# A change to a kernel

A Trainium2 kernel in Tile. Each change is traced through the code before it is run; then its result is given, and at the end why.

## The inputs

From the reference program:

~~~python
kernel_name = 'mk_decoder_postln_d2_seqx_r4_07ccd0'
~~~

The reference program's inputs, by name, type and shape:

~~~text
x: float32 [16, 128, 256]
ctx_1024: float32 [16, 128, 256]
mask_Bx1x1xS2_if1: int32 [16, 1, 1, 128]
L0_attn_c_attn_w: float32 [768, 256]
L0_attn_c_attn_b: float32 [768]
L0_attn_q2l_w: float32 [32, 16]
L0_attn_q2l_b: float32 [32]
L0_attn_kv2l_w: float32 [32, 16]
L0_attn_kv2l_b: float32 [32]
L0_attn_l2o_w: float32 [16, 32]
L0_attn_l2o_b: float32 [16]
L0_attn_wqk_w: float32 [32, 32]
L0_attn_wqk_b: float32 [32]
L0_attn_cproj_w: float32 [256, 256]
L0_attn_cproj_b: float32 [256]
L0_xattn_Wq: float32 [256, 256]
L0_xattn_bq: float32 [256]
L0_xattn_Wk: float32 [256, 256]
L0_xattn_bk: float32 [256]
L0_xattn_Wv: float32 [256, 256]
L0_xattn_bv: float32 [256]
L0_xattn_ln_gamma: float32 [256]
L0_xattn_ln_beta: float32 [256]
L0_ffn_w_gate: float32 [704, 256]
L0_ffn_w_up: float32 [704, 256]
L0_ffn_w_down: float32 [256, 704]
L1_attn_w_attn: float32 [512, 256]
L1_attn_b_attn: float32 [512]
L1_attn_w_k2: float32 [256, 256]
L1_attn_b_k2: float32 [256]
L1_attn_w_proj: float32 [256, 256]
L1_attn_b_proj: float32 [256]
L1_xattn_Wq: float32 [256, 256]
L1_xattn_bq: float32 [256]
L1_xattn_Wk: float32 [256, 256]
L1_xattn_bk: float32 [256]
L1_xattn_Wv: float32 [256, 256]
L1_xattn_bv: float32 [256]
L1_xattn_Wo: float32 [256, 256]
L1_xattn_bo: float32 [256]
L1_xattn_W1: float32 [256, 1024]
L1_xattn_b1: float32 [1024]
L1_xattn_W2: float32 [1024, 256]
L1_xattn_b2: float32 [256]
L1_xattn_g1: float32 [256]
L1_xattn_be1: float32 [256]
L1_xattn_g2: float32 [256]
L1_xattn_be2: float32 [256]
L1_ffn_weight: float32 [256, 256]
L1_ffn_bias: float32 [256]
~~~

## The kernel

This version passes the check below. Parts that the changes do not touch are left out, as marked.

~~~python
from contextlib import ExitStack
import concourse.bass as bass
import concourse.tile as tile
from concourse import mybir
from concourse._compat import with_exitstack
F32 = mybir.dt.float32
BF16 = mybir.dt.bfloat16
I32 = mybir.dt.int32
U32 = mybir.dt.uint32
AF = mybir.ActivationFunctionType
ALU = mybir.AluOpType
AX = mybir.AxisListType
B, T, D, H, HD, LAT = 16, 128, 256, 16, 16, 32
P = 128
NS = 6
W3 = 3 * 4
VW = HD + 1
FF = 704
NFC = 6
HID = 1024
EPS = 1e-5
COLS = [
    ("qkv", 6), ("x0q", 2), ("a1q", 4), ("a1k", 4), ("a1k2", 4), ("x1q", 4), ("x1k", 4), ("b1", 8),
# ... lines 24 to 30 left out
BIASES = [
    ("qkv", 0, 0, 512), ("x0q", 0, 128, 256), ("a1qk", 0, 256, 512), ("a1k2", 0, 384, 256), ("x1q", 2, 384, 256),
# ... lines 33 to 38 left out
    at, out = 0, {}
# ... lines 40 to 45 left out
ARRAYS = [
    ("xT", (P, 2, B * T)), ("x", (B, T, D)), ("ctxT", (P, 2, B * T)), ("mask", (1, B * T)),
# ... lines 48 to 51 left out
    ("w_x0q", (P, 2, D)), ("w_x0kv", (P, 2, 2 * D)),
# ... lines 53 to 58 left out
class Clock:
    def __init__(self):
        self.free = dict(PE=0.0, V=0.0, S=0.0, GP=0.0, Q=1.0)
# ... lines 62 to 67 stand in the diff
        return max((self.wrote.get(self.key(i), ("", 0.0))[1] + 0.06 for i in ins), default=0.0) - begin
    @staticmethod
    def key(ap):
        t = getattr(ap, "tensor", None)
        return getattr(t, "name", None) if t is not None else getattr(ap, "name", None)
    def run(self, eng, out, ins, cost, after=0.0):
        at = self.free[eng]
        k = self.key(out)
        for by, when in (self.wrote.get(k, (eng, 0.0)), self.read.get(k, (eng, 0.0))):
            at = max(at, when + 0.06 if by != eng else 0.0)
        for i in ins:
            by, when = self.wrote.get(self.key(i), (eng, 0.0))
            at = max(at, when + 0.06 if by != eng or eng == "GP" else 0.0)
        end = at + cost
        self.free[eng] = end
        for i in ins:
            self.read[self.key(i)] = max((eng, end), self.read.get(self.key(i), (eng, 0.0)), key=lambda t: t[1])
        self.wrote[k] = (eng, end + after)
        self.last = max(self.last, end + after)
# ... lines 87 to 92 stand in the diff
    n = 1
    for s in ap.shape[1:]:
        n *= s
    return n
class Timed:
    def __init__(self, clock, name, engine):
        self._c, self._n, self._e = clock, name, engine
        self.engine = engine.engine
        self.filler = None
    def fill(self, out, ins):
        bank = self._c.fresh.pop(Clock.key(out), None)
        if bank is None or self.filler is None:
# ... lines 105 to 107 left out
        for _ in range(int(0.7 * self._c.wait(out, ins) / cost)):
            self._c.run("PE", bank, (), cost, 0.17)
            self._e.matmul(bank, lhsT=lhsT, rhs=rhs, start=True, stop=True)
    def _cost(self, op, out, ins, silu=False):
# ... lines 112 to 126 left out
        if self._n == "S":
            cost = 0.175 + n * 0.00081 + 0.09 * columns
            if op == "activation":
                table = "silu" if silu else "exp"
# ... lines 131 to 134 left out
        if self._n == "V":
            if op == "reciprocal":
                return 0.16 + n * 0.0062, 0.0
            if any("ps" in str(Clock.key(i)) for i in ins) or op in ("tensor_reduce", "bn_stats"):
# ... lines 139 to 147 left out
    def __getattr__(self, op):
        f = getattr(self._e, op)
        def call(*args, **kw):
# ... lines 151 to 154 left out
            self._c.run(self._n, aps[0], aps[1:], cost, after)
# ... lines 156 to 158 left out
def decoder_kernel(ctx: ExitStack, tc: tile.TileContext, a: dict, out: bass.AP):
    nc = tc.nc
    clock = Clock()
    V, S, PE, GP = (
        Timed(clock, n, e) for n, e in (("V", nc.vector), ("S", nc.scalar), ("PE", nc.tensor), ("GP", nc.gpsimd))
    )
    const = ctx.enter_context(tc.tile_pool(name="const", bufs=1))
    own = ctx.enter_context(tc.tile_pool(name="own", bufs=1))
    wk = ctx.enter_context(tc.tile_pool(name="wk", bufs=2))
    sm = ctx.enter_context(tc.tile_pool(name="sm", bufs=4))
    ps_s = ctx.enter_context(tc.tile_pool(name="ps_s", bufs=1, space=bass.MemoryType.PSUM))
    ps_p = ctx.enter_context(tc.tile_pool(name="ps_p", bufs=4, space=bass.MemoryType.PSUM))
    turns = {}
    def turn(name, n):
# ... lines 173 to 183 stand in the diff
        return t
    def mine(s, tag, shape, name, dtype=F32):
        return ring(own, f"{tag}{s}", 1, shape, dtype, name)
    w = {}
    def load(name, queue, shape=None, src=None):
        w[name] = const.tile(list(shape or a[name].shape), F32, tag=name, name=name)
        queue.dma_start(out=w[name], in_=a[name] if src is None else src)
        clock.load(w[name], 4 * _cols(w[name]))
    def load_heads(name, at=0, n=H, queue=nc.sync):
        if name not in w:
            w[name] = const.tile([P, 2, a[name].shape[2] // 2], F32, tag=name, name=name)
        src = a[name][:, :, 32 * at : 32 * (at + n)].rearrange("p k (h d) -> p k h d", d=32)
        for kc in range(2):
            queue.dma_start(
                out=w[name][:, kc, HD * at : HD * (at + n)].rearrange("p (h d) -> p h d", d=HD),
                in_=src[:, kc, :, :HD],
            )
            clock.load(w[name], 4 * HD * n, True)
    incoming = {}
    def load_input(b):
        s = b % NS
        t = mine(s, f"x{turn(f'x{s}', 2)}_", [P, 2, P], f"xT_in_{b}")
        nc.sync.dma_start(out=t, in_=a["xT"][:, :, b * T : (b + 1) * T])
        if b < 3:
            clock.load(t, 8 * P)
        else:
            arrives(t)
        incoming[b] = t
    def arrives(t):
        clock.wrote[clock.key(t)] = ("Q", max(clock.free["PE"], clock.free["Q"]) + 2.5)
    def raw(pool, tag, shape, src, queue, **kw):
        t = pool.tile(list(shape), F32, tag=tag, name=f"raw_{tag}", **kw)
        queue.dma_start(out=t, in_=src)
        clock.load(t, 4 * _cols(t))
        return t
    ctx.enter_context(tc.manual_schedule(engines={PE.engine, V.engine, S.engine, GP.engine, nc.sync.engine}))
# ... lines 220 to 226 left out
    raw_v = raw(wk, "e", (P, 2, D), a["w_qkv"][:, :, 2 * D :], nc.scalar, bufs=4)
    brow = own.tile([P, NB - 896], F32, tag="A3", name="brow")
    GP.memset(brow, 0.0)
# ... lines 230 to 234 left out
    clock.load(brow, 4 * 512 * 12 // P, True)
    raw_l2o = raw(own, "C3", (P, 4 * VW), a["w_l2o"], nc.sync)
    load_input(1)
    raws = {"w_gate": [], "w_up": []}
    for name, at, tag, n in (
        ("w_gate", 0, "e", 2), ("w_gate", 2, "A", 2), ("w_gate", 4, "B", 2),
        ("w_up", 0, "C", 2), ("w_up", 2, "D", 2), ("w_up", 4, "t2", 2),
    ):
        src = a[name][:, at : at + n, :]
        if tag in ("e", "t2"):
            t = raw(wk, tag, (P, n, D), src, nc.sync, bufs=4 if tag == "e" else 3)
        else:
            t = raw(own, f"{tag}{NS - 1}", (P, n, D), src, nc.sync)
# ... lines 248 to 251 left out
    for name in ("w_x0kv", "w_x0q", "blk"):
# ... lines 253 to 258 left out
        at = ROW[name]
        return rows[:, at.start - NADD : at.stop - NADD]
    ident = const.tile([P, P], F32, tag="ident", name="ident")
    GP.memset(ident, 0.0)
    GP.affine_select(
        out=ident, in_=ident, compare_op=ALU.not_equal, fill=1.0, base=0, pattern=[[-1, P]], channel_multiplier=1
    )
    unit = const.tile([P, 32], F32, tag="unit", name="unit")
    V.tensor_reduce(unit, ident.rearrange("p (r i) -> p i r", i=32), AX.X, ALU.add)
    later = const.tile([P, 2], F32, tag="later", name="later")
    V.tensor_scalar(later[:, 0:1], unit[:, 0:1], 1.0, None, ALU.subtract)
    V.tensor_tensor(later[:, 1:2], later[:, 0:1], unit[:, 1:2], ALU.add)
# ... lines 271 to 275 left out
    starts = {"qkv": 0, "x0q": COL["x0q"].start, "b1": b1, "b1b": b1 + 4}
    starts.update({(n, o): COL[n].start + o for n in ("a1q", "a1k2", "x1k") for o in range(2)})
    wides = {}
    for i, name in enumerate(starts):
        if i % 2 == 0:
            pair = own.tile([P, 2, P], F32, tag=("v", "y", "yT", "x0_", "x1_")[i // 2] + str(NS - 1), name="wide")
        wides[name] = pair[:, i % 2, :]
    def widen(name):
        at = starts[name]
        columns = cols[:, at : at + 8 : 2] if isinstance(name, tuple) else cols[:, at : at + 4]
        GP.tensor_copy(
# ... lines 287 to 290 left out
    GP.memset(ones3, 1.0)
    ident_b = const.tile([P, P], BF16, tag="ident_b", name="ident_b")
    GP.tensor_copy(ident_b, ident)
    wqk_b = const.tile([P, 1], F32, tag="wqk_b", name="wqk_b")
    GP.tensor_scalar(wqk_b, col("wqk"), LAT**-0.5, None, ALU.mult)
    causal = const.tile([P, 5, 64], BF16, tag="causal", name="causal")
    for i in range(0, 5, 2):
        n = min(2, 5 - i)
        cm = wk.tile([P, 2, 64], F32, tag="bd", name="cm", bufs=1)
        GP.memset(cm, 0.0)
        GP.affine_select(
# ... lines 302 to 304 left out
        GP.tensor_copy(causal[:, i : i + n, :], cm[:, :n, :])
    causal = causal.rearrange("p a b -> p (a b)")
    maxima = [const.tile([P, 4, 32], BF16, tag=f"maxima{i}", name=f"maxima{i}") for i in range(2)]
    for t in maxima:
        GP.memset(t, 0.0)
    spare = list(maxima)
    half = const.tile([P, 1], F32, tag="half", name="half")
    GP.memset(half, -0.5)
    pick = const.tile([P, 4], BF16, tag="pick", name="pick")
    pick_f = const.tile([P, 4], F32, tag="pick_f", name="pick_f")
    V.tensor_reduce(pick_f, unit[:, :W3].rearrange("p (i c) -> p c i", c=4), AX.X, ALU.add)
# ... lines 316 to 318 left out
    for i, term in ((1, -1753088.0), (2, -2560.0)):
        V.scalar_tensor_tensor(terms, unit[:, i : i + 1], term, terms, ALU.mult, ALU.add)
    parity, parity_half = (const.tile([P, 2], F32, tag=n, name=n) for n in ("parity", "parity_half"))
    for o in range(2):
        V.tensor_reduce(
            parity[:, o : o + 1], ident.rearrange("p (g o d) -> p o g d", o=2, d=HD)[:, o], AX.XY, ALU.add
        )
    dense = [const.tile([P, P], F32, tag=f"dense{o}", name=f"dense{o}") for o in range(2)]
    for o, t in enumerate(dense):
        GP.memset(t, 0.0)
        GP.tensor_copy(
            t[:, 64 * o : 64 * o + 64].rearrange("p (r d) -> p r d", d=HD),
            ident.rearrange("p (r d) -> p r d", d=32)[:, :, :HD],
# ... lines 332 to 335 left out
    GP.memset(strict, 1.0)
    GP.affine_select(
        out=strict, in_=strict, compare_op=ALU.is_gt, fill=0.0, base=0, pattern=[[1, P]], channel_multiplier=-1
    )
    GP.tensor_scalar(parity_half, parity, 0.5, None, ALU.mult)
    rows = const.tile([P, NROW - NADD], F32, tag="rows", name="rows")
    nc.gpsimd.dma_start(out=rows, in_=a["rows"][:, NADD:].partition_broadcast(P))
    clock.load(rows, 4 * (NROW - NADD))
    l2o = own.tile([P, H * VW], F32, tag="B3", name="l2o")
    nc.gpsimd.dma_start(out=l2o, in_=a["rows"][:, ROW["l2o"]].partition_broadcast(P))
    clock.load(l2o, 4 * H * VW)
    def psum(pool, tag, shape, name, dtype=F32):
        t = ring(pool, tag, 4, [P, 512], F32, "ps_" + name)
        clock.fresh[Clock.key(t)] = t[:, :]
# ... lines 350 to 358 left out
            v = v.rearrange("p (a b c) -> p a b c", b=shape[1], c=shape[2])
        return v
    def bank(shape, name, dtype=F32):
# ... lines 362 to 369 stand in the diff
            t = work("silu", 1, [P, n], "term", BF16)
            S.copy(t, left)
            to = dst if i == 1 else work("fC", 1, [P, n], "left")
            V.scalar_tensor_tensor(to, t, later[:, i : i + 1], left, ALU.mult, ALU.add)
            left = to
    bts = [
        (at, const.tile([P, n], BF16, tag=f"bt{at}", name=f"bt{at}"))
        for at, n in ((0, P), (P, 3 * P), (4 * P, 3 * P), (7 * P, NB - 7 * P))
    ]
    def bt(at, n):
        first, t = [i for i in bts if i[0] <= at][-1]
        return t[:, at - first : at - first + n]
    def bias_block(p, name, spread):
# ... lines 383 to 385 left out
        else:
            PE.matmul(p, lhsT=wides[name], rhs=ident, start=True, stop=True)
    def bias_blocks(*blocks):
        at, n = blocks[0][0], len(blocks)
        p = bank((n, P), f"bias_{at}")
        for i, (_, name, spread) in enumerate(blocks):
            bias_block(p[:, i, :], name, spread)
        t = work("t2", 3, [P, n * P], f"bias_{at}")
        S.copy(t, p)
        three_terms(bt(at, n * P), t, n * P)
    bias_blocks((0, "qkv", False))
    PE.filler = (ident_b, ones3.unsqueeze(1).to_broadcast([P, 4, P]))
    place = {name: (g, c, n) for name, g, c, n in BIASES}
    three_terms(bt(896, NB - 896), brow, NB - 896)
    g, c, n = place["a1p"]
    twice = bt(c, n)[32 * g : 32 * g + 32, :]
    GP.tensor_scalar(twice, twice, 2.0, None, ALU.mult)
    bl = const.tile([P, H * VW], BF16, tag="bl", name="bl")
    def bias_row(p, name, waits=()):
        PE.fill(p, waits)
        if name == "l2o":
            g, src = 0, bl
        else:
            g, c, n = place[name]
# ... lines 410 to 446 stand in the diff
        PE.matmul(p, lhsT=bt(c, P), rhs=sel[:, g : g + n // P, :], start=True, stop=False)
        for c in range(p.shape[1]):
            for kc in range(2):
                PE.matmul(
                    p[:, c, :], lhsT=weight[:, kc, c * P : (c + 1) * P], rhs=rhs[:, kc, :], start=False,
                    stop=(kc == 1 and c == p.shape[1] - 1),
                )
# ... lines 454 to 458 left out
    def by_groups(ss, lhsT, rhs, start, stop):
        for c in range(4):
            for r in range(4):
                PE.matmul(ss[:, r, c, :], lhsT=lhsT(r, c), rhs=rhs(r, c), start=start, stop=stop and c == 3)
    def quad(name):
        t = ring(ps_s, "s", 1, [P, 4, 512], F32, "ps_" + name)
        clock.fresh[Clock.key(t)] = t[:, 0, :]
        return t.rearrange("p r (c n) -> p r c n", n=P)
    def by_parity(dst, p):
        for o in range(2):
            S.activation(dst[:, 2 * o : 2 * o + 2, :], p, AF.Identity, scale=parity[:, o : o + 1])
    def attention(b, s, q, k, v, masked, name):
# ... lines 471 to 473 left out
        def begin(ss, transposed_):
            for g in range(4 if masked is None else 0):
                for r in range(4):
                    at = 96 + 32 * (r - g)
                    PE.matmul(
                        ss[rs[g], r, :, :], lhsT=ident_b[rs[r], rs[r]],
                        rhs=causal[rs[r], at : at + P].unsqueeze(1).to_broadcast([32, 4, P]), start=True, stop=False,
                    )
            for r in range(4):
                if masked is not None:
                    m = masked[32 * r : 32 * r + 3, :]
                    o = ones3[32 * r : 32 * r + 3, :]
                    PE.matmul(
                        ss[:, r], lhsT=m if transposed_ else o,
                        rhs=(o if transposed_ else m).unsqueeze(1).to_broadcast([3, 4, P]), start=True, stop=False,
                    )
        yield "PE", "quad", "mx", q, k
# ... lines 491 to 510 stand in the diff
        st = quad(f"st_{name}")
        if masked is not None:
            begin(st, True)
        w3 = [slice(32 * r, 32 * r + W3) for r in range(4)]
        PE.fill(st, [mT])
        for c in range(4):
            for r in range(4):
                PE.matmul(st[:, r, c, :], lhsT=k[rs[r], c, :], rhs=q[rs[r], c % nq, :], start=masked is None, stop=False)
            for r in range(4):
                PE.matmul(
# ... lines 521 to 537 stand in the diff
                h = 8 * (c % 2) + 2 * r + c // 2 if pairs else 8 * (r // 2) + 2 * c + r % 2
                PE.matmul(
                    yp[32 * c : 32 * c + 32, r if pairs else 2 * (r % 2) + r // 2, :], lhsT=v[:, h * VW : h * VW + 32], rhs=e[r][:, c, :],
# ... lines 541 to 552 stand in the diff
        y = mine(s, "y", [P, D], f"y_{name}")
        V.tensor_tensor(
            y.rearrange("p (b i d) -> p b i d" if pairs else "p (i b d) -> p b i d", b=2, d=HD), t[:, :, :, :HD],
            ri.to_broadcast([P, 2, 8, HD]), ALU.mult,
        )
        return y
    def with_bias(b, s, name, tag):
        t = mine(s, tag, [P, D], f"xb_{name}_{b}")
# ... lines 561 to 574 stand in the diff
    def to_grid(dst, src, n, size, top, least, magic, low, name):
# ... lines 576 to 606 stand in the diff
    def fp4(dst, src, width, name):
        yield from to_grid(dst, src, width // 16, 16, 6.0, 1e-12, 1.5 * 2.0**22, 1.0 - 2.0**-23, name)
    def fp6(dst, src, width, name):
        yield from to_grid(dst, src, width // 32, 32, 7.5, 1e-30, 1.5 * 2.0**20, None, name)
    wv = const.tile([P, 2, H * VW], F32, tag="wv", name="wv")
    def fold_values():
        yield "PE", "p"
        t = bank((4, P), "fold_t")
# ... lines 615 to 626 stand in the diff
        PE.matmul(p, lhsT=kT, rhs=raw_l2o, start=True, stop=True)
        m = own.tile([P, 8 * VW], F32, tag="A4", name="fold_md")
# ... lines 629 to 635 stand in the diff
                PE.matmul(
                    p[:, oc * 8 * VW : (oc + 1) * 8 * VW], lhsT=vT[:, 2 * kc + oc, :], rhs=m, start=True, stop=True
                )
            S.copy(wv[:, kc, :], p)
        p = bank((H * VW,), "fold_b")
        for oc in range(2):
            PE.matmul(
                p[:, oc * 8 * VW : (oc + 1) * 8 * VW], lhsT=col("qkv", 4 + oc).to_broadcast([P, P]), rhs=m,
                start=True, stop=False,
            )
            for i in range(2):
                at = (2 * oc + i) * 4 * VW
                PE.matmul(
                    p[:, at : at + 4 * VW], lhsT=col("kv2l").to_broadcast([P, P]), rhs=raw_l2o, start=False, stop=(i == 1)
                )
        V.tensor_tensor(l2o, p, l2o, ALU.add)
        three_terms(bl, l2o, H * VW)
        release("wv", [bl, wv])
    def later_biases():
        for blocks in (
# ... lines 656 to 662 stand in the diff
        v = mine(s, "v", [P, H * VW + HD], f"v_{name}")
        GP.memset(v[:, H * VW :], 0.0)
        return v
    def l0_attn(b, s):
        if b not in incoming:
            load_input(b)
        xT = incoming[b]
        xs[b] = new_x(b, s, "in")
        nc.sync.dma_start(out=xs[b], in_=a["x"][b])
        yield "PE", "p", xT
# ... lines 673 to 678 stand in the diff
        q = mine(s, "B", [P, 4, P], f"q0_{b}")
        k = mine(s, "C", [P, 4, P], f"k0_{b}")
        rot = mine(s, "D", [P, 4, P], f"rot_{b}")
        yield "PE", "quad", qk
        ps = quad(f"lat_{b}")
        PE.fill(ps, [qk])
        parts = [(x + y, x, y, 2 * j) for j, x in enumerate(("q2l", "kv2l")) for y in ("", "_p")]
        for i, (name, _, _, at) in enumerate(parts):
            for c in range(2):
                for r in range(4):
                    PE.matmul(
                        ps[64 * c : 64 * c + 64, r, i, :],
                        lhsT=w["w_" + name][32 * r : 32 * r + 32, 64 * (r % 2) : 64 * (r % 2) + 64],
# ... lines 692 to 708 stand in the diff
        yield "PE", "bt", y
        yT = yield from features(y, s, f"a0_{b}")
        h = yield from out_proj(yT, w["w_cproj"], "cproj", xs[b], s, f"a0_{b}")
        xs[b] = new_x(b, s, "a0")
        yield from layernorm(xs[b], h, f"a0_{b}")
    def context(b, s, name):
        t = mine(s, "ctx", [P, 2, P], f"ctx_{name}_{b}")
        nc.sync.dma_start(out=t, in_=a["ctxT"][:, :, b * T : (b + 1) * T])
        arrives(t)
        return t
    def l0_xattn(b, s, ctx_):
        yield "PE", "p", ctx_
# ... lines 721 to 745 stand in the diff
        z = mine(s, "C", [P, D], f"z_x0_{b}")
        yield from layernorm_affine(z, h, "x0g", xb, f"x0i_{b}")
        xs[b] = new_x(b, s, "x0")
        yield from layernorm(xs[b], z, f"x0_{b}")
    gu = const.tile([P, 2, 2, FF], F32, tag="gu", name="gu")
    down = const.tile([P, NFC, D], F32, tag="down", name="qw_down")
    wf = const.tile([P, 2, D], F32, tag="qw_f1", name="qw_f1")
    def quantised_weights():
        yield ("V",)
        downs = []
        for which, name in enumerate(("w_gate", "w_up")):
            for t, i, j in raws[name]:
                q = t[:, i : i + 2, :].rearrange("p j d -> p (j d)")
                yield from fp4(q, q, 2 * D, f"{name}_{j}")
                yield "PE", "p"
                p = bank((4, P), f"wt_{name}_{j}")
                for jj in range(2):
# ... lines 763 to 774 stand in the diff
                downs.append((which, at // P, n, q))
        for j, f0, n, q in downs:
            yield from fp4(q, q, n, f"down_{j}_{f0}")
            yield "PE", "p"
            t = bank((3, P), f"wt_down_{j}_{f0}")
# ... lines 780 to 800 stand in the diff
        yield from fp4(q, xs[b], D, f"x_{b}")
        qT = yield from features(q, s, f"xq_{b}")
        h = mine(s, "A", [P, FF], f"hh_{b}")
        w2 = FF // 2
        for j in range(2):
            cs = slice(j * w2, (j + 1) * w2)
            yield "PE", "p2", qT
            pg, pu = (bank((w2,), f"{n}_{b}_{j}") for n in ("pg", "pu"))
# ... lines 809 to 825 stand in the diff
        p = bank((D,), f"dn_{b}")
# ... lines 827 to 832 stand in the diff
        yield from layernorm(xs[b], r, f"f0_{b}")
    def l1_attn(b, s):
        xT = yield from features(xs[b], s, f"x1a_{b}")
        sc = HD**-0.5
        q = mine(s, "B", [P, 2, P], f"a1q_{b}")
        k = mine(s, "C", [P, 4, P], f"a1k_{b}")
        qa = mine(s, "A", [P, 2, P], f"a1qa_{b}")
        ka = mine(s, "D", [P, 4, P], f"a1ka_{b}")
# ... lines 841 to 853 stand in the diff
                ALU.mult, ALU.add,
            )
        v = values(s, f"a1_{b}")
        v3 = v[:, : H * VW].rearrange("p (h d) -> p h d", d=VW)
        GP.memset(v3[:, :, HD : HD + 1], 1.0)
        GP.tensor_copy(v3[:, :, :HD], xs[b].rearrange("p (h d) -> p h d", d=HD))
# ... lines 860 to 883 stand in the diff
        )
        m = [pair[r // 2][:, r % 2] for r in range(4)]
        yield "PE", "p", er, *pair
        p = bank((2, P), f"yt_{b}")
        PE.fill(p, m)
        for i in range(2):
            PE.matmul(p[:, i, :], lhsT=y[:, i * P : (i + 1) * P], rhs=ident, start=(i == 0), stop=False)
        for i in range(2):
            for o in range(2):
                for j in range(4):
                    PE.matmul(
                        p[32 * j : 32 * j + 32, i, :],
                        lhsT=er[: P - 1, 4 * i + j, 2 * o : 2 * o + 2, :].rearrange("p o d -> p (o d)"),
# ... lines 897 to 930 stand in the diff
        h = yield from out_proj(yT, w["w_x1o"], "x1o", xs[b], s, f"x1_{b}")
        t = mine(s, "C", [P, D], f"x1_{b}")
        yield from layernorm_affine(t, h, "g1", row("be1"), f"x1i_{b}")
        tT = yield from features(t, s, f"x1t_{b}")
# ... lines 935 to 943 stand in the diff
        p = bank((D,), f"ff2_{b}")
# ... lines 945 to 950 stand in the diff
        yield from layernorm_affine(z, h, "g2", xb, f"x1j_{b}")
        xs[b] = new_x(b, s, "x1")
        yield from layernorm(xs[b], z, f"x1_{b}")
    def l1_ffn(b, s):
        yield "V", xs[b]
        if b + NS < B:
            load_input(b + NS)
        q = mine(s, "y", [P, D], f"f1q_{b}")
        yield from fp6(q, xs[b], D, f"f1_{b}")
        qT = yield from features(q, s, f"f1_{b}")
        h = yield from out_proj(qT, wf, "f1", xs[b], s, f"f1_{b}")
        y = mine(s, "y", [P, D], f"out_{b}")
        yield from layernorm(y, h, f"f1_{b}")
        nc.sync.dma_start(out=out[b], in_=y)
    def stages(b, s):
        ctx_ = context(b, s, "")
        yield from l0_attn(b, s)
        yield from l0_xattn(b, s, ctx_)
        yield from l0_ffn(b, s)
        yield from l1_attn(b, s)
# ... lines 971 to 977 stand in the diff
        if name == "place":
            name = f"place{NS - 1}"
# ... lines 980 to 987 stand in the diff
            at = max([at] + (tiles or [self.ready]))
# ... lines 989 to 1011 stand in the diff
    for name in ("w_x1q", "w_x1k"):
# ... lines 1013 to 1026 stand in the diff
def _arrays(i):
    import numpy as np
    f = np.float32
# ... lines 1030 to 1058 left out
    x1q = heads32(X1["bq"]).reshape(4, P).T.copy()
    x1q[HD::32] = HD**0.5
    cols = {
# ... lines 1062 to 1065 left out
        "x0q": X0["bq"].reshape(2, P).T,
# ... lines 1067 to 1083 left out
    out = {
        "xT": split(i["x"].reshape(-1, D).T), "x": i["x"], "ctxT": split(i["ctx_1024"].reshape(-1, D).T),
        "mask": i["mask_Bx1x1xS2_if1"].reshape(1, -1),
        "cols": np.concatenate([cols[n] for n, _ in COLS], 1),
        "rows": np.concatenate([rows[n] for n, _ in ROWS])[None, :],
# ... lines 1089 to 1093 left out
        "w_x0q": split(X0["Wq"].T), "w_x0kv": split(np.concatenate([X0["Wk"], X0["Wv"]], 0).T),
# ... lines 1095 to 1122 left out
~~~

## The check

Each version is built for the chip and then run in the instruction-level simulator with its race detector on. The run must end, and the outputs must be finite and agree with the reference within bounds. A version can fail by a data race, a semaphore race, a deadlock, NaN or inf, wrong values, a read of memory that it has not written, or a refusal by the build. The simulator fills memory that was never written with NaN and refuses most reads of bytes that still belong to an earlier tile. Tile gives a tile its slot at its first write; tiles of one tag take their slots in the order in which the code first writes them, while other ready work may be reordered; a deadlock over slots is found when the kernel is built. The race detector takes semaphore waits and drains, with what follows from them, as order. Queue order serves between TensorE's matmuls and transposes, except in the row-tile case below; on another engine it does not order a compute instruction's write after an earlier compute instruction's read, whatever the distance. It also counts as data races, when nothing orders them, two engines on one PSUM bank and 32-partition quadrant, reads included; two matmuls from different row tiles of one tiling mode into one bank and quadrant; and two Pool instructions in which different Q7 cores both read or both write the same 16 partitions, the cores being counted from each operand's start partition. A wait on an engine's compute instruction covers its earlier compute instructions. Most reads of SBUF or PSUM bytes last written under another tensor's name are refused, padding included.

## Change 1, to the kernel above

~~~diff
--- before.py
+++ after.py
@@ -62,6 +62,7 @@
         self.wrote, self.read = {}, {}
         self.mode = self.table = None
         self.last = 0.0
+        self.kept = set()
         self.fresh = {}
     def wait(self, out, ins):
         begin = max(self.free["PE"], self.read.get(self.key(out), ("", 0.0))[1] + 0.06)
@@ -87,6 +88,8 @@
     def load(self, out, size, small=False):
         self.free["Q"] += size * P / (0.28e6 if not small else 0.1e6)
         self.wrote[self.key(out)] = ("Q", self.free["Q"] + 2.0)
+    def ends(self, ap):
+        return float("inf") if self.key(ap) in self.kept else self.done(ap)
     def done(self, ap):
         return max(t.get(self.key(ap), ("", 0.0))[1] for t in (self.wrote, self.read))
 def _cols(ap):
@@ -173,11 +176,16 @@
         turns[name] = turns.get(name, -1) + 1
         return turns[name] % n
     rings = {}
+    size = {}
+    opened = []
     def ring(pool, tag, bufs, shape, dtype, name):
         t = pool.tile(shape, dtype, tag=tag, name=name, bufs=bufs)
         held = rings.setdefault(tag, [])
+        size[tag] = bufs
+        opened.append(t)
+        clock.kept.add(clock.key(t))
         if len(held) >= bufs:
-            old = min(held, key=clock.done)
+            old = min(held, key=clock.ends)
             held.remove(old)
             clock.read[Clock.key(t)] = ("", clock.done(old))
         held.append(t)
@@ -362,8 +370,9 @@
         return psum(ps_p, "p", shape, name, dtype)
     def work(tag, bufs, shape, name, dtype=F32):
         return ring(wk, tag, bufs, shape, dtype, name)
-    def small(n, tag, name, bufs=4):
-        return ring(sm, tag, bufs, [P, n], F32, name)
+    now = []
+    def small(n, tag, name):
+        return ring(sm, f"{tag}{now[-1].s}", 1, [P, n], F32, name)
     def three_terms(dst, src, n):
         left = src
         for i in range(2):
@@ -410,37 +419,39 @@
             src = bt(c, n)
         PE.matmul(p, lhsT=sel[:, g, :], rhs=src, start=True, stop=False)
     def moments(h, name):
+        yield "V", h
         st = small(6, "bnst", f"st_{name}")
         V.bn_stats(st, h)
         mv = small(2, "bnmv", f"mv_{name}")
         V.bn_aggr(mv, st)
-        ve = small(1, "ve", f"ve_{name}")
-        GP.tensor_scalar(ve, mv[:, 1:2], EPS, None, ALU.add)
-        r = small(1, "rstd", f"rstd_{name}")
-        GP.tensor_tensor(r, ve, half, ALU.pow)
-        return mv[:, 0:1], r
+        yield "GP", mv
+        t = small(3, "rstd", f"rstd_{name}")
+        GP.tensor_scalar(t[:, 0:1], mv[:, 1:2], EPS, None, ALU.add)
+        r = t[:, 1:2]
+        GP.tensor_tensor(r, t[:, 0:1], half, ALU.pow)
+        return mv[:, 0:1], r, t[:, 2:3]
     def layernorm(dst, h, name):
-        m, r = moments(h, name)
-        mr = small(1, "mr_", f"mr_{name}")
+        m, r, mr = yield from moments(h, name)
         GP.tensor_scalar(mr, m, r, -1.0, ALU.mult, ALU.mult)
-        yield "S", mr
+        yield "S", mr, h
         S.activation(dst, h, AF.Identity, bias=mr, scale=r)
     def layernorm_affine(dst, h, g, shift, name):
-        m, r = moments(h, name)
+        m, r, _ = yield from moments(h, name)
+        yield "V", m
         V.scalar_tensor_tensor(h, h, m, row(g), ALU.subtract, ALU.mult)
-        yield "V", r, shift
+        yield "V", r, shift, h
         V.scalar_tensor_tensor(dst, h, r, shift, ALU.mult, ALU.add)
     xs = {}
     def new_x(b, s, name):
         k = turn(f"x{s}", 2)
         return mine(s, f"x{k}_", [P, D], f"x_{name}_{b}")
     def transposed(src, n_chunks, dst, name):
-        for c0 in range(0, n_chunks, 4):
-            n = min(4, n_chunks - c0)
-            t = bank((n, P), f"tr_{name}_{c0}")
-            for i in range(n):
-                PE.transpose(t[:, i, :], src[:, (c0 + i) * P : (c0 + i + 1) * P], ident)
-            S.copy(dst[:, c0 : c0 + n, :], t)
+        yield "PE", "p", src
+        t = bank((n_chunks, P), f"tr_{name}")
+        for i in range(n_chunks):
+            PE.transpose(t[:, i, :], src[:, i * P : (i + 1) * P], ident)
+        yield "S", t
+        S.copy(dst, t)
     def project(p, weight, rhs, bias):
         PE.fill(p, [rhs])
         g, c, n = place[bias]
@@ -491,20 +502,22 @@
         ss = quad(f"s_{name}")
         begin(ss, False)
         by_groups(ss, lambda r, c: q[rs[r], c % nq, :], lambda r, c: k[rs[r], c, :], False, True)
+        yield "V", ss
         nm = small(16, "nm", f"nm_{name}")
         V.tensor_reduce(nm, ss.rearrange("p r c n -> p (r c) n"), AX.X, ALU.max, negate=True)
         nm = nm.rearrange("p (r c) -> p r c", c=4)
         mx = spare.pop(0)
-        left = [small(16, "left", f"left{i}_{name}").rearrange("p (r c) -> p r c", c=4) for i in range(2)]
+        left = small(16, "left", f"left_{name}").rearrange("p (r c) -> p r c", c=4)
         V.tensor_copy(mx[:, :, 0:4], nm)
-        V.tensor_tensor(left[0], nm, mx[:, :, 0:4], ALU.subtract)
-        V.tensor_copy(mx[:, :, 4:8], left[0])
-        V.tensor_tensor(mx[:, :, 8:12], left[0], mx[:, :, 4:8], ALU.subtract)
+        V.tensor_tensor(left, nm, mx[:, :, 0:4], ALU.subtract)
+        V.tensor_copy(mx[:, :, 4:8], left)
+        V.tensor_tensor(mx[:, :, 8:12], left, mx[:, :, 4:8], ALU.subtract)
         yield "PE", "p", mx
         t = bank((P,), f"tm_{name}", BF16)
         PE.transpose(t, mx.rearrange("p r c -> p (r c)"), ident_b)
         release("mx", [mx])
         spare.append(mx)
+        yield "S", "mT", t
         mT = work("mT", 2, [P, P], f"mT_{name}", BF16)
         S.copy(mT, t)
         yield "PE", "quad", "e", mT
@@ -521,17 +534,18 @@
                     st[:, r, c, :], lhsT=pick[w3[r], c : c + 1].to_broadcast([W3, P]), rhs=mT[w3[r], :],
                     start=False, stop=masked is None or c == 3,
                 )
-        pair = []
+        pair = [work("e", 4, [P, 2, 4, P], f"e_{name}_{i}") for i in range(2)]
         for i in range(2):
-            pair.append(work("e", 4, [P, 2, 4, P], f"e_{name}_{i}"))
+            yield "S", st, *pair
             S.activation(pair[i], st[:, 2 * i : 2 * i + 2], AF.Exp)
             if masked is None:
+                yield "GP", pair[i], pair[1], *([st] if i == 0 else [])
                 GP.affine_select(
                     out=pair[i], in_=pair[i], compare_op=ALU.is_ge, fill=0.0, base=0, pattern=[[0, 8], [1, P]],
                     channel_multiplier=-1,
                 )
         e = [pair[r // 2][:, r % 2] for r in range(4)]
-        yield "PE", "p", pair[1], v
+        yield "PE", "p", *pair, v
         yp = bank((4, P), f"yp_{name}")
         for r in range(4):
             for c in range(4):
@@ -541,12 +555,14 @@
                     start=True, stop=True,
                 )
         release("e", pair)
+        yield "S", "t2", yp
         ys = work("t2", 3, [P, 4, P], f"ys_{name}")
         S.copy(ys, yp)
         yield "PE", "p", ys
         t = bank((4 * P,), f"ty_{name}")
         for c in range(4):
             PE.transpose(t[:, c * P : (c + 1) * P], ys[:, c, :], ident)
+        yield "V", t
         t = t.rearrange("p (i b d) -> p b i d" if pairs else "p (b i d) -> p b i d", b=2, d=32)
         ri = small(16, "ri", f"ri_{name}").rearrange("p (b i d) -> p b i d", b=2, d=1)
         V.reciprocal(ri, t[:, :, :, HD : HD + 1])
@@ -561,14 +577,14 @@
         GP.tensor_tensor(t, xs[b], row(name), ALU.add)
         return t
     def features(y, s, name):
-        yield "PE", "p", y
         yT = mine(s, "yT", [P, 2, P], f"yT_{name}")
-        transposed(y, 2, yT, name)
+        yield from transposed(y, 2, yT, name)
         return yT
     def out_proj(yT, weight, bias, residual, s, name):
         yield "PE", "p", yT
         p = bank((D,), f"op_{name}")
         product(p, yT, weight, bias)
+        yield "V", p
         h = mine(s, "yT", [P, D], f"h_{name}")
         V.tensor_tensor(h, p, residual, ALU.add)
         return h
@@ -576,31 +592,31 @@
         width = n * size
         lock = "fC" if width > D else "fc"
         yield "V", lock, src
+        st = work(lock, 1, [P, width], f"fc_{name}")
         s3 = src.rearrange("p (n s) -> p n s", s=size)
-        am, sc, rc = (small(n, k, f"{k}_{name}", 2) for k in ("am", "sc", "rc"))
+        am, sc, rc = (ring(sm, k + lock, 1, [P, n], F32, f"{k}_{name}") for k in ("am", "sc", "rc"))
         V.tensor_reduce(am, s3, AX.X, ALU.max, apply_absolute_value=True)
         V.tensor_scalar(sc, am, 1.0 / top, least, ALU.mult, ALU.max)
         V.reciprocal(rc, sc)
         if low is not None:
             V.tensor_scalar(rc, rc, low, None, ALU.mult)
+        yield "V", rc, sc, st
         xn = dst
         x3 = xn.rearrange("p (n s) -> p n s", s=size)
-        yield "V", rc
         V.tensor_tensor(x3, s3, rc.unsqueeze(2).to_broadcast([P, n, size]), ALU.mult)
-        yield "V", xn
-        st = work(lock, 1, [P, width], f"fc_{name}")
+        yield "V", xn, sc, st
         V.tensor_scalar(st.bitcast(U32), xn.bitcast(U32), 0x7F800000, None, ALU.bitwise_and)
         V.tensor_scalar(st, st, 1.0, magic, ALU.max, ALU.mult)
         if low is None:
+            yield "S", "silu", xn, st, sc
             ab = work("silu", 1, [P, width], f"ft_{name}")
             S.activation(ab, xn, AF.Abs)
+            yield "V", ab, st, sc
             V.scalar_tensor_tensor(xn, ab, -(2.0**-23), xn, ALU.mult, ALU.add)
-        yield "V", xn, st
+        yield "V", xn, st, sc
         V.tensor_tensor(xn, xn, st, ALU.add)
-        yield "V", xn
         V.tensor_tensor(xn, xn, st, ALU.subtract)
-        release(lock, [st])
-        yield "V", xn
+        yield "V", xn, sc
         V.tensor_tensor(
             dst.rearrange("p (n s) -> p n s", s=size), x3, sc.unsqueeze(2).to_broadcast([P, n, size]), ALU.mult
         )
@@ -615,12 +631,13 @@
         for kc in range(2):
             for oc in range(2):
                 PE.transpose(t[:, 2 * kc + oc, :], raw_v[:, kc, oc * P : (oc + 1) * P], ident)
+        yield "S", t
         vT = own.tile([P, 4, P], F32, tag="B4", name="fold_vT")
         S.copy(vT, t)
         yield "PE", "p"
         t = bank((P,), "fold_k")
         PE.transpose(t, w["w_kv2l"], ident)
-        kT = work("fc", 1, [P, P], "fold_kT")
+        kT = own.tile([P, P], F32, tag="D4", name="fold_kT")
         S.copy(kT, t)
         yield "PE", "p"
         p = bank((4 * VW,), "fold_m")
@@ -629,7 +646,7 @@
         GP.memset(m, 0.0)
         S.copy(m[:64, : 4 * VW], p[:64, :])
         S.copy(m[64:, 4 * VW :], p[64:, :])
-        yield "PE", "p2"
+        yield "PE", "p2", "fC", "silu"
         for kc in range(2):
             p = bank((H * VW,), f"fold_w{kc}")
             for oc in range(2):
@@ -656,7 +673,7 @@
             ((128, "x0q", False), (256, "a1q", True), (384, "a1k2", True)),
             ((512, "x1k", True), (640, "b1", False), (768, "b1b", False)),
         ):
-            yield "PE", "p"
+            yield "PE", "p", "t2", "fC", "silu"
             bias_blocks(*blocks)
         release("bt", [t for _, t in bts])
     def values(s, name):
@@ -673,6 +690,7 @@
         p = bank((4, P), f"qk_{b}")
         project(p, w["w_qkv"], xT, "qkv")
         qk = mine(s, "A", [P, 4, P], f"qk_{b}")
+        yield "S", p
         S.copy(qk, p)
         cos = w["cosT"].unsqueeze(1).to_broadcast([P, 4, P])
         sin = w["sinT"].unsqueeze(1).to_broadcast([P, 4, P])
@@ -692,17 +710,21 @@
                         rhs=qk[32 * r : 32 * r + 32, at + c, :], start=True, stop=True,
                     )
         for j, dst in ((0, rot), (2, k)):
+            yield "V", "t22", ps
             ro = [work("t2", 3, [P, 4, P], f"rope{i}_{j}_{b}") for i in range(2)]
             for i, tab in enumerate((cos, sin)):
                 V.scalar_tensor_tensor(ro[i], ps[:, :, j + i, :], col(parts[j + i][0]), tab, ALU.add, ALU.mult)
+            yield "GP", *ro, *([ps] if j == 0 else [])
             GP.tensor_tensor(dst, ro[0], ro[1], ALU.add)
         yield "PE", "p", rot
         p = bank((4, P), f"qfk_{b}")
         PE.matmul(p, lhsT=w["w_wqk"], rhs=rot, start=True, stop=True)
+        yield "S", p
         S.activation(q, p, AF.Identity, bias=wqk_b, scale=LAT**-0.5)
         yield "PE", "p", "wv", xT
         p = bank((H * VW,), f"v0_{b}")
         product(p, xT, wv, "l2o")
+        yield "S", p
         v = values(s, f"a0_{b}")
         S.copy(v[:, : H * VW], p)
         y = yield from attention(b, s, q, k, v, None, f"a0_{b}")
@@ -721,25 +743,29 @@
         p = bank((2 * D,), f"x0kv_{b}")
         product(p, ctx_, w["w_x0kv"], "x0kv")
         kv = mine(s, "A", [P, 2 * D], f"kv_{b}")
+        yield "S", p
         S.copy(kv, p)
         xT = yield from features(xs[b], s, f"x0_{b}")
-        yield "PE", "p", kv, xT
+        yield "PE", "p2", kv, xT
         p2 = bank((2, P), f"x0m_{b}")
         for c in range(2):
             PE.matmul(
                 p2[:, c, :], lhsT=kv[:, c * P : (c + 1) * P], rhs=kv[:, D + c * P : D + (c + 1) * P],
                 start=True, stop=True,
             )
+        p = bank((2, P), f"x0q_{b}")
+        project(p, w["w_x0q"], xT, "x0q")
+        yield "S", p, p2
+        qT = mine(s, "B", [P, 2, P], f"x0q_{b}")
+        S.copy(qT, p)
+        yield "V", "bd", p2
         bd = work("bd", 1, [P, 2, P], f"bd_{b}")
         V.tensor_tensor(bd, p2, w["blk"].unsqueeze(1).to_broadcast([P, 2, P]), ALU.mult)
-        p = bank((2, P), f"x0q_{b}")
-        project(p, w["w_x0q"], xT, "x0q")
-        qT = mine(s, "B", [P, 2, P], f"x0q_{b}")
-        S.copy(qT, p)
         yield "PE", "p", bd, qT
         p3 = bank((2, P), f"x0a_{b}")
         for c in range(2):
             PE.matmul(p3[:, c, :], lhsT=qT[:, c, :], rhs=bd[:, c, :], start=True, stop=True)
+        yield "V", p3
         h = mine(s, "yT", [P, D], f"h_x0_{b}")
         V.tensor_tensor(h, p3.rearrange("p a b -> p (a b)"), xs[b], ALU.add)
         xb = with_bias(b, s, "x0b", "y")
@@ -763,12 +789,12 @@
                     for kc in range(2):
                         PE.transpose(p[:, 2 * kc + jj, :], q[:, jj * D + kc * P : jj * D + (kc + 1) * P], ident)
                 n = min(2 * P, FF - j * P)
+                yield "S", p
                 for kc in range(2):
                     S.copy(
                         gu[:, which, kc, j * P : j * P + n],
                         p[:, 2 * kc : 2 * kc + 2, :].rearrange("p j n -> p (j n)")[:, :n],
                     )
-                yield ("V",)
             for at, n in ((0, 384), (384, 320)):
                 q = mine(NS - 1, "ABCD"[len(downs)], [P, n], f"raw_down_{which}_{at}")
                 nc.sync.dma_start(out=q, in_=a["w_down"][:, which, at : at + n])
@@ -780,21 +806,22 @@
             for f in range(3):
                 m = min(P, n - f * P)
                 PE.transpose(t[:m, f, :], q[:, f * P : f * P + m], ident)
+            yield "S", t
             if f0 == 0:
                 S.copy(down[:, 0:3, j * P : (j + 1) * P], t)
             else:
                 S.copy(down[:, 3:5, j * P : (j + 1) * P], t[:, 0:2, :])
                 S.copy(down[:64, 5, j * P : (j + 1) * P], t[:64, 2, :])
-            yield ("V",)
         release("gu", [gu, down])
         release("place", [gu])
         for j in range(2):
+            yield "V", "t2"
             q = work("t2", 3, [P, D], f"raw_f1_{j}")
             nc.sync.dma_start(out=q, in_=a["w_f1"][:, j, :])
-            yield ("V",)
+            arrives(q)
+            yield "V", q
             yield from fp6(q, q, D, f"wf1_{j}")
-            yield "PE", "p"
-            transposed(q, 2, wf[:, :, j * P : (j + 1) * P], f"wf1_{j}")
+            yield from transposed(q, 2, wf[:, :, j * P : (j + 1) * P], f"wf1_{j}")
     def l0_ffn(b, s):
         yield "V", "gu", xs[b]
         q = mine(s, "y", [P, D], f"xq_{b}")
@@ -809,17 +836,20 @@
             for which, p in enumerate((pg, pu)):
                 for kc in range(2):
                     PE.matmul(p, lhsT=qT[:, kc, :], rhs=gu[:, which, kc, cs], start=(kc == 0), stop=(kc == 1))
+            yield "S", "silu", pg, pu
             si = work("silu", 1, [P, w2], f"silu_{b}_{j}")
             S.activation(si, pg, AF.Silu)
+            yield "V", si, pu
             V.tensor_tensor(h[:, cs], si, pu, ALU.mult)
         yield from fp4(h, h, FF, f"h_{b}")
-        yield "PE", "p2", h
         hT = [mine(s, "B", [P, 4, P], f"hT0_{b}"), mine(s, "C", [P, 2, P], f"hT1_{b}")]
-        transposed(h, 4, hT[0], f"hq_{b}")
+        yield from transposed(h, 4, hT[0], f"hq_{b}")
+        yield "PE", "p"
         t = bank((2, P), f"tr_hq_{b}_5")
         for f in (4, 5):
             n = min(P, FF - f * P)
             PE.transpose(t[:n, f - 4, :], h[:, f * P : f * P + n], ident)
+        yield "S", t
         S.copy(hT[1][:, 0, :], t[:, 0, :])
         S.copy(hT[1][:64, 1, :], t[:64, 1, :])
         yield "PE", "p", *hT
@@ -827,6 +857,7 @@
         for f in range(NFC):
             n = min(P, FF - f * P)
             PE.matmul(p, lhsT=hT[f // 4][:n, f % 4, :], rhs=down[:n, f, :], start=(f == 0), stop=(f == NFC - 1))
+        yield "V", p
         r = mine(s, "yT", [P, D], f"h_f0_{b}")
         V.tensor_tensor(r, p, xs[b], ALU.add)
         xs[b] = new_x(b, s, "f0")
@@ -841,13 +872,17 @@
         yield "PE", "p", xT
         p = bank((4, P), f"a1qk_{b}")
         project(p, w["w_a1qk"], xT, "a1qk")
+        yield "S", p
         S.activation(q, p[:, 0:2, :], AF.Identity, scale=sc)
+        by_parity(k, p[:, 2:4, :])
+        yield "V", q
         V.scalar_tensor_tensor(qa, q, 0.02, q, ALU.mult, ALU.min)
-        by_parity(k, p[:, 2:4, :])
         yield "PE", "p", xT
         p = bank((2, P), f"a1k2_{b}")
         project(p, w["w_a1k2"], xT, "a1k2")
+        yield "S", p
         S.activation(ka[:, 2:4, :], p, AF.Tanh, scale=sc * 0.01)
+        yield "GP", ka
         for o in range(2):
             GP.tensor_scalar(
                 ka[:, 2 * o : 2 * o + 2, :], ka[:, 2:4, :], parity_half[:, o : o + 1], parity_half[:, o : o + 1],
@@ -860,24 +895,28 @@
         ahead = mine(s, "yT", [P, D], f"ahead_{b}")
         nc.sync.dma_start(out=ahead[: P - 1, :], in_=xs[b][1:P, :])
         y = yield from attention(b, s, q, k, v, None, f"a1_{b}")
-        yield "PE", "quad", "e", ka, qa
+        yield "V", y
         er = mine(s, "C", [P, 8, 4, HD], f"er_{b}")
         GP.memset(er[:, :, 1:3, :], 0.0)
         V.tensor_tensor(
             er[: P - 1, :, 0:4:3, :], ahead[: P - 1, :].rearrange("p (n o d) -> p n o d", o=2, d=HD),
             y[: P - 1, :].rearrange("p (n o d) -> p n o d", o=2, d=HD), ALU.subtract,
         )
+        yield "PE", "quad", "e", ka, qa
         ss = quad(f"ma_{b}")
         rs = [slice(32 * r, 32 * r + 32) for r in range(4)]
         for c in range(4):
             for r in range(4):
                 PE.matmul(ss[:, r, c, :], lhsT=ka[rs[r], c, :], rhs=qa[rs[r], c % 2, :], start=True, stop=True)
         pair = [work("e", 4, [P, 2, 4, P], f"maT_{b}_{i}") for i in range(2)]
+        yield "V", ss, *pair
         V.tensor_tensor(
             pair[0].rearrange("p r c n -> p (r c) n"), ss[:, 0:2].rearrange("p r c n -> p (r c) n"),
             strict.unsqueeze(1).to_broadcast([P, 8, P]), ALU.mult,
         )
+        yield "S", ss, *pair
         S.copy(pair[1], ss[:, 2:4])
+        yield "GP", *pair
         GP.affine_select(
             out=pair[1], in_=pair[1], compare_op=ALU.is_gt, fill=0.0, base=0, pattern=[[0, 8], [1, P]],
             channel_multiplier=-1,
@@ -897,34 +936,42 @@
                         rhs=m[j][: P - 1, 2 * o + i, :], start=False, stop=(i == 1 and o == 1),
                     )
         release("e", pair)
+        yield "S", p
         yT = mine(s, "yT", [P, 2, P], f"yT_a1_{b}")
         S.copy(yT, p)
         h = yield from out_proj(yT, w["w_a1p"], "a1p", xs[b], s, f"a1_{b}")
         xs[b] = new_x(b, s, "a1")
         yield from layernorm(xs[b], h, f"a1_{b}")
     def l1_xattn(b, s, ctx_):
+        yield "V", "mi"
         mi = work("mi", 2, [P, P], f"mi_{b}", I32)
         nc.sync.dma_start(out=mi, in_=a["mask"][:, b * T : (b + 1) * T].partition_broadcast(P))
         q = mine(s, "B", [P, 2, P], f"x1q_{b}")
         k = mine(s, "C", [P, 4, P], f"x1k_{b}")
-        yield "PE", "p", ctx_
+        arrives(mi)
+        yield "V", "mb", mi
         mb = work("mb", 2, [P, P], f"mb_{b}")
         V.tensor_scalar(mb, mi, 0.0, None, ALU.not_equal)
         mr = mine(s, "mr", [P, P], f"mr_{b}", BF16)
         V.tensor_scalar(mr, mi, 0.0, terms, ALU.is_equal, ALU.mult)
+        yield "PE", "p", ctx_, mb
         p = bank((2, P), f"x1k_{b}")
         project(p, w["w_x1k"], ctx_, "x1k")
+        yield "S", p, mb
         by_parity(k, p)
+        yield "GP", k, mb
         GP.tensor_tensor(k, k, mb.unsqueeze(1).to_broadcast([P, 4, P]), ALU.mult)
         yield "PE", "p", ctx_
         p = bank((H * VW,), f"x1v_{b}")
         product(p, ctx_, w["w_x1v"], "x1v")
+        yield "S", p
         v = values(s, f"x1_{b}")
         S.copy(v[:, : H * VW], p)
         xT = yield from features(xs[b], s, f"x1_{b}")
         yield "PE", "p", xT
         p = bank((2, P), f"x1q_{b}")
         project(p, w["w_x1q"], xT, "x1q")
+        yield "S", p
         S.activation(q, p, AF.Identity, scale=HD**-0.5)
         y = yield from attention(b, s, q, k, v, mr, f"x1_{b}")
         yT = yield from features(y, s, f"x1y_{b}")
@@ -935,9 +982,10 @@
         ff = []
         for i in range(2):
             yield "PE", "p", tT
-            ff.append(mine(s, "AD"[i], [P, 4, P], f"ff{i}_{b}"))
             p = bank((4, P), f"ff_{b}_{i}")
             project(p, w["w_1"][:, :, 4 * i * P : 4 * (i + 1) * P], tT, f"b1_{i}")
+            yield "S", p
+            ff.append(mine(s, "AD"[i], [P, 4, P], f"ff{i}_{b}"))
             S.activation(ff[i], p, AF.Relu)
         xb = with_bias(b, s, "be2", "B")
         yield "PE", "p", *ff
@@ -945,6 +993,7 @@
         bias_row(p, "x1b2", ff)
         for c in range(8):
             PE.matmul(p, lhsT=ff[c // 4][:, c % 4, :], rhs=w["w_2"][:, c, :], start=False, stop=(c == 7))
+        yield "V", p
         h = mine(s, "yT", [P, D], f"h_ff_{b}")
         V.tensor_tensor(h, p, t, ALU.add)
         z = mine(s, "y", [P, D], f"z_x1_{b}")
@@ -971,7 +1020,9 @@
         yield from l1_xattn(b, s, ctx_)
         yield from l1_ffn(b, s)
         release(f"place{s}", [xs[b]])
-    free = {"fc": [0.0], "fC": [0.0], "e": [0.0, 0.0], "mx": [0.0, 0.0], "gu": [], "wv": [], "bt": []}
+    places = {"quad": ("s", 1), "p": ("p", 1), "p2": ("p", 2), "t2": ("t2", 1), "t22": ("t2", 2)}
+    places.update((tag, (tag, 1)) for tag in ("fc", "fC", "silu", "bd", "mT", "mi", "mb"))
+    free = {"e": [0.0, 0.0], "mx": [0.0, 0.0], "gu": [], "wv": [], "bt": []}
     for s in range(NS):
         free[f"place{s}"] = [0.0] if s < NS - 1 else []
     def release(name, tiles):
@@ -980,8 +1031,8 @@
         at = max(clock.done(t) for t in tiles)
         free[name].extend([at] * (B if name in ("gu", "wv", "bt") else 1))
     class Run:
-        def __init__(self, age, gen, need):
-            self.age, self.gen, self.need, self.ready = age, gen, need, 0.0
+        def __init__(self, age, s, gen, need):
+            self.age, self.s, self.gen, self.need, self.ready, self.held = age, s, gen, need, 0.0, []
         def start(self):
             at = clock.free[self.need[0]]
             tiles = [clock.wrote.get(clock.key(n), ("", 0.0))[1] + 0.06 for n in self.need[1:] if not isinstance(n, str)]
@@ -989,23 +1040,31 @@
             for n in self.need[1:]:
                 if not isinstance(n, str):
                     continue
-                if n == "quad" or n[0] == "p" and n in ("p", "p2"):
-                    held = sorted(clock.done(t) for t in rings.get("s" if n == "quad" else "p", []))
-                    k = 1 if n == "quad" else int(n[1:] or 1)
-                    if len(held) == (1 if n == "quad" else 4):
+                if n in places:
+                    tag, k = places[n]
+                    held = sorted(clock.ends(t) for t in rings.get(tag, []))
+                    if len(held) == size.get(tag):
                         at = max(at, held[k - 1])
                 elif not free[n]:
                     return None
                 else:
                     at = max(at, min(free[n]))
+            if at == float("inf"):
+                return None
             return at
         def step(self):
             for n in self.need[1:]:
                 if isinstance(n, str) and n in free:
                     free[n].remove(min(free[n]))
             clock.last = 0.0
+            now[:] = [self]
             self.need = next(self.gen, None)
             self.ready = clock.last
+            named = [clock.key(n) for n in (self.need or ())[1:] if not isinstance(n, str)]
+            was = self.held + opened
+            self.held = [t for t in was if clock.key(t) in named]
+            clock.kept.difference_update({clock.key(t) for t in was} - set(named))
+            opened.clear()
     for name, at in (("w_a1qk", 0), ("w_a1qk", H), ("w_a1k2", 0)):
         load_heads(name, at)
     load("w_a1p", nc.sync)
@@ -1013,14 +1072,19 @@
         load_heads(name)
     for name in ("w_x1v", "w_x1o", "w_1", "w_2"):
         load(name, nc.sync)
-    runs = [Run(-1, fold_values(), ("PE",)), Run(0.7, later_biases(), ("PE",)), Run(0.5, quantised_weights(), ("V",))]
+    runs = [
+        Run(-1, NS, fold_values(), ("PE",)), Run(0.7, NS, later_biases(), ("PE",)),
+        Run(0.5, NS, quantised_weights(), ("V",)),
+    ]
+    opened.clear()
+    clock.kept.clear()
     for b in range(B):
-        runs.append(Run(b, stages(b, b % NS), ("PE", f"place{b % NS}")))
+        runs.append(Run(b, b % NS, stages(b, b % NS), ("PE", f"place{b % NS}")))
     while runs:
         able = [(r.start(), r.age, r) for r in runs]
         able = [r for r in able if r[0] is not None]
         first = min(r[0] for r in able)
-        run = min((r for r in able if r[0] <= first + 0.35), key=lambda r: r[1])[2]
+        run = min((r for r in able if r[0] <= first), key=lambda r: (not r[2].held, round(r[2].ready / 3), r[1]))[2]
         run.step()
         if run.need is None:
             runs.remove(run)
~~~

### Trace

1. Inventory.
   - Clock: `kept` set and `ends`, which gives infinity for kept tiles.
   - `ring`: records `size` and `opened`, adds each tile to `kept`, and picks by `ends`.
   - `small`: tag per `s`, bufs 4 to 1.
   - `moments`, both layernorms, `transposed`: more yields. `ve`, `rstd` and `mr_` become one 3-column tile.
   - `attention`: one `left`, and yields around ss (tag s), mT, e, t2 and the p banks.
   - `out_proj`, l0, x0, a1, x1 and ffn parts: yields before evacuations. x0 takes `p2`.
   - `to_grid`: `st` opened earlier, and am/sc/rc become `ring(sm, k + lock, 1, ...)`. The lock's `release` is removed.
   - `fold_values`: kT moves to own tag D4.
   - Scheduler: `places` replaces the free lists of fc and fC. `Run` gains `s` and `held`. The choice window 0.35 becomes 0, with held runs preferred.

2. `small`. Is a one-slot tag per `s` safe? Batches b and b+6 share `s`, but b+6 needs `place{s}`, which `release(f"place{s}", [xs[b]])` gives at the end of b. Inside one batch, mv is last read by GP in `mr` or by V in the affine form, before the next `moments`. In attention, `nm`, `left` and `ri` are finished before the next call. The three NS runs never call `small`. Closed.

3. `left` as one tile: `left = nm - mx[0:4]`, `mx[4:8] = left`, `mx[8:12] = left - mx[4:8]`. These are the same values as before. The `rstd` columns are 0 for var+eps, 1 for the power, 2 for -m*r, each written by GP before its read. Closed.

4. `sm` space per partition, at 32-byte padding. Before: bnst, bnmv, ve, rstd and mr_ at 4x32 each is 640; nm, left and ri at 4x64 each is 768; am, sc and rc at 2x192 each is 1152. The sum is 2560. After: 6x(96+192) = 1728, plus 3x(64+192) = 768, giving 2496. It shrinks. Closed.

5. Fold's D4. `kT` is written and then read by `PE.matmul(p, lhsT=kT, ...)`. Could batch 4 write its `rot` (tag D4) in between? Batch 4's xT comes through `arrives`, at max(PE, Q)+2.5 with every initial weight load already on the Q clock, while fold's early yields name no late load. Fold also has age -1. This is unlikely, and is not followed further.

6. `step` keeps a tile only while every yield names it. In attention, ss is named to its reduce, mT to its matmuls, st to both Exp halves, and ys to its transposes. `pair` is limited to two pairs, four slots, by `free["e"]`. In rope, `*ro` is named up to the GP add, and `ps` is named at j=0 in the GP yield and again in `"V", "t22", ps`. In x0, `p2` is named in `"S", p, p2` and `"bd", p2`. In x1, `mb` is named until k's multiply. These close.

7. One gap: the raw_f1 `q` (tag t2) is `src` in `to_grid`. The yield `"V", rc, sc, st` does not name it, so it leaves `kept` and is not restored, because `was = self.held + opened`. The slots can then hold q, a rope pair and a waiting ys, four against three. The ys holder frees by PE transposes and the rope pair by a GP add, neither of which needs q's V work, so the printed lines show no sure cycle. It remains a weakness.

8. `to_grid`, the tile `st`: opened after `yield "V", lock, src`, and named in every yield up to `"V", xn, st, sc`. Then come add, subtract, and `yield "V", xn, sc`. `st` is out of `kept` here, so fc (or fC) reads as free to another run.

9. `sc` is not finished there. Its last read is the multiply by `sc.unsqueeze(2)` after that yield. Its tag is `scfc` or `scfC`, with bufs 1, and `places` has no entry for it. Who keeps another run from opening the next `sc`? Only the lock, already free, or the order of choice.

10. By numbers. Let run A's subtract end on V at time E. Then `clock.free["V"]` = E, `wrote[xn]` = E, and `done(st)` = E. A's need is ("V", xn, sc), so its start is max(E, E+0.06) = E+0.06. Run B has been waiting at `yield "V", lock, src` with an old src. It had no start while `st` was kept (infinity gives None). Now its start is max(E, old src, done(st)) = E. The costs visible for V in the reciprocal branch return `after` = 0.0; the others are left out, and a positive `after` on the subtract would only push A later relative to `free["V"]`.

11. Does preference for held runs save A? The choice is made over `r[0] <= first`, and first is at most E. A, at E+0.06, is not among the candidates, so `not r[2].held` never compares A with B. Another V step D chosen at E would raise `free["V"]`, after which A and B tie and A wins. That rescue needs D to beat B on `round(ready / 3)` or age, and a long-waiting B has the lower ready time. The rescue is possible, not assured.

12. What B's step emits: `V.tensor_reduce(am, ...)` and `V.tensor_scalar(sc, am, ...)`. am_A is dead, so `am_B` gets its slot. `sc_B` needs the only slot of `scfc`, which still belongs to sc_A. sc_A's last reader is A's multiply, also on V, traced after B's step. V is in `tc.manual_schedule(engines=...)`, and its queue is strict FIFO by the Trainium skill's PSUM page. V stands at the write of sc_B and waits for an instruction behind it: a cycle over a slot.

13. Was this covered before? Earlier, am, sc and rc had `bufs` 2, and the lock was likewise released before the last multiply. B's sc then took the second slot while A's waited. The change removes that slot and leaves the early hand-over, so the constant 2 was load-bearing.

14. Does the contention occur? `fc` serves the fp4 of x and the fp6 of f1 for 16 batches, and the wf1 weights. Batches reach `yield "V", "gu", xs[b]` and stop until `release("gu", ...)` adds all entries at once, so several then queue for the same `fc`. `fC` serves each batch's h. Among these dozens of hand-overs, one with a waiting B and no intervening V step is likely.

15. Remaining places. The `p2` waits in x0 and fold match two banks. `later_biases` names t2, fC and silu and uses them inside one step. In x1, `yield "V", "mi"` precedes the mask DMA, and `mr` is per `s`. The ffn's `ff` tiles are written after their yield. New operand uses match old engines and memories. No other fault is found.

16. Weighing. The first-ranked fault is the one-slot `sc` tag handed over while its last V read is pending, giving a slot cycle found at the build. The t2 gap in step 7 is weaker. What would allow a pass is each hand-over being saved by an intervening V step, or the manual schedule letting A's ready multiply go ahead. The forecast is a deadlock.

Verdict before the run: it deadlocks (chance of passing: 35 in 100).

### Result

The version deadlocked.

~~~text
DeadlockException: Deadlock detected!
Tile sc_x_1_1855 (needed by I-1858, InstTensorScalarPtr from kernel.py::159) is waiting for a slot of tag 'scfc' of pool 'sm' (bufs=1); all of that tag's slots are held by sc_x_0_1788.
If the tiles on a line above must be live at the same time, raise bufs= for their tag or give some of them another tag.
  line 1183, in kernel: with _tile.TileContext(nc) as tc:
~~~

## Trying a fix

Steps 9 to 13 found it: `sc_x_1_1855` waits for the only `scfc` slot, held by `sc_x_0_1788`, whose last multiply was not yet traced. `st` must stay named until that multiply. Step 7's unnamed `src` is the same slip and is mended too.

~~~diff
--- before.py
+++ after.py
@@ -601,5 +601,5 @@
         if low is not None:
             V.tensor_scalar(rc, rc, low, None, ALU.mult)
-        yield "V", rc, sc, st
+        yield "V", rc, sc, st, src
         xn = dst
         x3 = xn.rearrange("p (n s) -> p n s", s=size)
@@ -617,5 +617,5 @@
         V.tensor_tensor(xn, xn, st, ALU.add)
         V.tensor_tensor(xn, xn, st, ALU.subtract)
-        yield "V", xn, sc
+        yield "V", xn, sc, st
         V.tensor_tensor(
             dst.rearrange("p (n s) -> p n s", s=size), x3, sc.unsqueeze(2).to_broadcast([P, n, size]), ALU.mult
~~~

With `st` kept, `fc` and `fC` read as occupied until the multiply by `sc` is traced, so the next `sc` write follows its slot's last reader in the V queue. No space is added. The raw `q` now holds its `t2` place longer, which could leave runs holding `p` banks and `t2` tiles waiting on each other, though many must coincide. A later slot fault hidden by this build stop weighs more. Chance of passing: 73 in 100.

The patched version passed the check.

The run confirms that the patched version builds and passes; it was not run on a chip. The patch cures the fault for the check. It gives up the early hand-over of `fc` and `fC`, so another run's reduce can no longer be traced before the multiply. Two slots for `sc` would be another place to mend. The hunk that adds `src` was never tested alone, so neither its need nor its effect is proven. It does not mend step 7's gap in full: the raw `q` goes through `fp6`, where `low` is None, and the later `yield "V", ab, st, sc` names neither `src` nor `xn`, so `q` still leaves `kept` there before its last uses.

## Why change 1 failed

The case turns on order. With the engines under `tc.manual_schedule`, a write that needs a slot cannot wait for a reader traced behind it on the same engine. The rule comes from the code's scheduling and from the result, a slot wait found at the build. Before the change `sc` had two slots, shared by the users of `fc` and `fC`, which left room for a hand-over just as early; the version passed with them.

On a chip. The build stops while the instructions are being ordered, so no program exists and nothing reaches a chip.

The trace in hindsight. The forecast was right. Steps 8 to 13 decided it.

The reading in step 7 that `q` is not restored is sound, but its t2 doubt stays open: the message does not settle it, and the patched version names `src` there but drops `q` at `yield "V", ab, st, sc`; one pass with part of the gap left does not show that the gap is harmless. Step 10 rested on left-out lines for V's `after`, and step 14's likelihood was an estimate; the result settles that a hand-over did occur. Step 5 left the D4 question open; the patched version uses the same D4 tile and passed. The step 4 sums recount correctly to 2560 and 2496.

Two statements are false, though neither changes the forecast. Step 11 says that D must beat B on `round(ready / 3)` or age, but the key compares `not r[2].held` first, so a D that holds a tile beats a B that holds none. Step 15 says that the `p2` wait in fold matches two banks, but after that yield the step opens three: `fold_w0`, `fold_w1` and `fold_b`.

To carry over. When a change cuts a tag to one slot and guards it by a lock tied to another tile, check that every yield up to the guarded tile's last reader still names the lock's tile.
